# A change to a kernel

A Trainium2 kernel in raw Bass. Each change is traced through the code before it is run; then its result is given, and at the end why.

## The inputs

From the reference program:

~~~python
kernel_name = 'mk_adaln_ffn_d2_seqx_r4_cb9d26'
~~~

The reference program's inputs, by name, type and shape:

~~~text
x: float32 [4, 512, 256]
cond_8: float32 [4, 8]
L0_cond_weight: float32 [8, 256, 256]
L0_cond_mask: float32 [256, 256]
L0_cond_bias: float32 [256]
L0_ffn_router_w: float32 [8, 256]
L0_ffn_expert_weights: float32 [8, 256, 256]
L1_cond_W_base: float32 [256, 256]
L1_cond_b_base: float32 [256]
L1_cond_As: float32 [8, 16, 256]
L1_cond_Bs: float32 [8, 256, 16]
L1_ffn_gate_w: float32 [256, 8]
L1_ffn_exp_gate: float32 [8, 256, 352]
L1_ffn_exp_up: float32 [8, 256, 352]
L1_ffn_exp_down: float32 [8, 352, 256]
L1_ffn_sh_gate: float32 [2, 256, 352]
L1_ffn_sh_up: float32 [2, 256, 352]
L1_ffn_sh_down: float32 [2, 352, 256]
~~~

## The kernel

This version passes the check below. Parts that the changes do not touch are left out, as marked.

~~~python
from contextlib import ExitStack
import concourse.bass as bass
from concourse import mybir
ALU = mybir.AluOpType
ACT = mybir.ActivationFunctionType
AX = mybir.AxisListType
F32 = mybir.dt.float32
F16 = mybir.dt.float16
I32 = mybir.dt.int32
P = 128
HI, LO = 0, 1
PASSES = ((HI, HI), (LO, HI), (HI, LO))
SWB = 64.0
SH0 = SWB
SX = 8.0
SW = 64.0
SWC = 32.0
SH1 = SX * SWC
SA = 512.0
LORA_SCALE = 2.0
EPS_TOPK = 1e-6
FAR = 1e30
def build_program(nc, cond_row, cond_er, xT, x, wc, mask, bias0, router, w0, wbase, bias1, lora_a, lora_b,
                  gate, w1, out):
    _, KT, N = xT.shape
    D = KT * P
    B = cond_er.shape[1]
    G = wc.shape[1]
    E = gate.shape[2]
    S = N // B
    NT = N // P
    TPB = S // P
    PAIRS = E // 2
    PW = 2 * D
    NEXP, WE = w1.shape[1:]
    FT = 3
    F = (WE - FT * D) // (2 * KT)
    FS = [min(P, F - P * f) for f in range(FT)]
    SHARED = NEXP - E
    FLAT = NEXP * WE
    NP = NT
    PIECE = FLAT // NP
    K_TOP = 2
    TILES = (N * K_TOP + E * (P - 1)) // P
    PAD = E // 2
    LOOPS = (TILES - 5) // 2
    TWO = NT // 2
    SF = SHARED * F
    REST = SF % P
    ST = SF // P + 1
    SR = [P] * (ST - 1) + [REST]
    EARLY = 3 * ST
    DOWN = {ST + 1: 0, EARLY - 1: 1, EARLY + 1: 2}
    WARM = 9
    SCALED = {EARLY + 1: (0,), EARLY + 2: (1,), B * ST - 2: (2,), B * ST - 1: (3,)}
    G2 = G - 2
    ROW = 2 * D + 2
    w1_flat = w1.rearrange("p e w -> p (e w)")
    slot_rows = nc.dram_tensor("slot_rows", (TILES * P, ROW), F16).ap()
    results = nc.dram_tensor("results", (P + K_TOP * N, D), F32).ap()
    with ExitStack() as ctx:
        def sb(name, shape, dt, where=ctx):
            return where.enter_context(nc.sbuf_tensor(name, shape, dt))
        def sem(name):
            return ctx.enter_context(nc.semaphore(name))
        def flat(ap):
            return ap.rearrange("p a b -> p (a b)")
        xrow = sb("xrow", [P, NT, ROW], F16)
        hs = sb("hs", [P, 2, KT, N], F16)
        x1 = sb("x1", [P, NT, D], F32)
        w1s = sb("w1s", [P, 2, FLAT], F16)
        wls = sb("wls", [P, B, 2, KT, D], F16)
        rs = sb("rs", [P, 2, 2, KT, E], F16)
        rin = sb("rin", [P, 2, KT, E], F32)
        ycol = sb("ycol", [P, B * G], F32)
        ercol = sb("ercol", [P, B], F32)
        b_in = sb("b_in", [P, 2, KT], F32)
        b_sc = sb("b_sc", [P, 2, KT], F32)
        ident = sb("ident", [P, P], F32)
        ident16 = sb("ident16", [P, P], F16)
        before = sb("before", [P, P], F16)
        ones16 = sb("ones16", [P, P], F16)
        zrow = sb("zrow", [P, ROW], F16)
        rank_e = sb("rank_e", [P, E], F32)
        tile_no = sb("tile_no", [1, TILES, E], F32)
# ... lines 86 to 93 left out
        st = sb("st", [P, 9, NT], F32)
        M1, K1, M2, SUM, S2, REC, BIAS, W1, W2 = (st[:, i, :] for i in range(9))
        cnt = sb("cnt", [P, E], I32)
        scan = sb("scan", [P, 2, PAD + E], F32)
        base = sb("base", [P, E], F32)
        idx = sb("idx", [P, 2, NT], I32)
        tef = sb("tef", [1, TILES], F32)
        te = sb("te", [1, TILES], I32)
        te4 = sb("te4", [1, LOOPS, 4], I32)
        exp_warm = sb("exp_warm", [1, 1], F32)
        warm = sb("warm", [P, 512], F16)
        xs = xrow[:, :, 0:2 * D].rearrange("p t (a k n) -> p t a k n", a=2, k=KT)
        place = xrow[:, :, 2 * D:ROW].bitcast(I32)
        l0 = ExitStack()
        w0s = sb("w0s", [P, 2, KT, E * D], F16, l0)
        first = ExitStack()
        wbs = sb("wbs", [P, B, 2, KT, D], F16, first)
        mask_in = sb("mask_in", [P, KT * D], F32, first)
        wacc = sb("wacc", [P, B, KT * D], F32, first)
        first.close()
        second = ExitStack()
        piece = sb("piece", [P, 2, PIECE], F32, second)
        la = sb("la", [P, D], F32, second)
        lb = sb("lb", [P, D], F32, second)
        lbw = sb("lbw", [P, 2, D], F32, second)
        wb_in = sb("wb_in", [P, KT * D], F32, second)
        wl = sb("wl", [P, 2, KT * D], F32, second)
        second.close()
        l0.close()
        sil = sb("sil", [P, 2, S], F32)
        prod = sb("prod", [P, 2, S], F32)
        rows = sb("rows", [P, 2, ROW], F16)
        rT = sb("rT", [P, 2, 2, KT, P], F16)
        ract = sb("ract", [P, 2, 2, F], F16)
        aT = sb("aT", [P, 2, FT, 2, P], F16)
        yb = sb("yb", [P, 2, D], F32)
        yg = [sb("yg", [P, K_TOP, TPB, D], F32)[:],
              wls[:].rearrange("p b a k d -> p (b a k d)").bitcast(F32).rearrange("p (k t d) -> p k t d", k=K_TOP, t=TPB)]
        acts = sb("acts", [P, 2, ST, 2, S], F16)
        ids = sb("ids", [P, 2], I32)
        wc_in = x1[:].rearrange("p a b -> p (a b)").rearrange("p (g w) -> p g w", g=G)
        w0_in = [w1s[:, hl, FLAT - (n + 1) * 2 * KT * PW:FLAT - n * 2 * KT * PW].bitcast(F32)
                 .rearrange("p (k w) -> p k w", k=KT) for hl in range(2) for n in range(2)]
        x_in = [w1s[:, hl, FLAT - 4 * KT * PW - (n + 1) * 2 * KT * S:FLAT - 4 * KT * PW - n * 2 * KT * S].bitcast(F32)
                .rearrange("p (k w) -> p k w", k=KT) for hl in range(2) for n in range(2)]
        diag_at = FLAT - 4 * KT * PW - 4 * KT * S - 2 * 2 * G * P
        diag = w1s[:, HI, diag_at:diag_at + 2 * 2 * G * P].bitcast(F32).rearrange("p (b g m) -> p b g m", b=2, g=G)
        bank = [ctx.enter_context(nc.psum_tensor(f"bank{i}", [P, 512], F32)) for i in range(8)]
        bank16 = [b[:].bitcast(F16) for b in bank]
        names = (
            "s_y",
            "s_mask",
            "s_small",
            "s_xm",
            "s_lw",
            "s_zero",
            "s_const",
            "s_pool",
            "s_dve",
            "s_warm",
            "s_diag",
            "s_wbp",
            "s_wacc",
            "s_wbhi",
            "s_wblo",
            "s_xhi",
            "s_xlo",
            "s_rsp",
            "s_bsc",
            "s_h",
            "s_hhi",
            "s_hlo",
            "s_w0hi",
            "s_w0sc",
            "s_w0lo",
            "s_log",
# ... lines 170 to 213 left out
            "s_scaled",
            "s_add1",
            "s_cmb",
            "s_out",
        )
        sm = {n: sem(n) for n in names}
# ... lines 220 to 227 left out
        SMALL = 16 * 5
        block = ctx.enter_context(nc.Block())
        def w_gu(hl, k, g, f):
            full = SF - REST
            o = k * 2 * SF + (g * full + f * P if f < ST - 1 else 2 * full)
            return w1s[:, hl, o:o + (P if f < ST - 1 else 2 * REST)]
        def w_dn(hl, f):
            o = KT * 2 * SF + f * D
            return w1s[0:SR[f], hl, o:o + D]
        def chunk(c, hl):
            return xs[:, c * TPB:(c + 1) * TPB, hl].rearrange("p t k n -> p k t n")
        def side(i):
            return (i + i // EARLY) % 2
        def h_bank(i):
            return bank[(i + 4) % 6 if i < B * KT else 4 + i % 2]
        def turned():
            return bank[6][:, 0:2 * D].rearrange("p (t k n) -> p t k n", t=2, k=KT)
        def known(i):
            return not isinstance(i, int) or 0 <= i < TILES
        def again(i):
            return not isinstance(i, int) or i >= 2
        def landed(i, par):
            return i * 8 + (16 - 8 * par)
        def run_tiles(eng, step, ahead):
            for s in range(-2, 3):
                step(s, s % 2)
            pairs = (TILES - 3 - ahead) // 2
            with eng.Fori(0, pairs) as j:
                step(j * 2 + 3, 1)
                step(j * 2 + 4, 0)
            for s in range(3 + 2 * pairs, TILES + 1):
                step(s, s % 2)
        @block.sync
        def _(sp):
            sp.dma_start(ycol[:], cond_row.partition_broadcast(P).rearrange("p a n -> p (a n)")).then_inc(sm["s_y"], 16)
            for i in range(4):
                sp.dma_start(wc_in[:, 2 * i:2 * i + 2, :], wc[:, 2 * i:2 * i + 2, :]).then_inc(s_wc[i], 16)
            sp.dma_start(mask_in[:], mask).then_inc(sm["s_mask"], 16)
            sp.dma_start(b_in[:, 0], bias0).then_inc(sm["s_small"], 16)
            sp.dma_start(b_in[:, 1], bias1).then_inc(sm["s_small"], 16)
            sp.dma_start(rin[:, 0], router).then_inc(sm["s_small"], 16)
            sp.dma_start(rin[:, 1], gate).then_inc(sm["s_small"], 16)
            sp.dma_start(ercol[:], cond_er).then_inc(sm["s_small"], 16)
            for c in range(B):
                sp.dma_start(x_in[c], xT[:, :, c * S:(c + 1) * S]).then_inc(s_xin[c], 16)
            for c in range(B):
                sp.dma_start(w0_in[c], w0[:, :, c * PW:(c + 1) * PW]).then_inc(s_w0in[c], 16)
            sp.wait_ge(sm["s_wacc"], 3)
            sp.wait_ge(sm["s_wbp"], 1)
            sp.dma_start(x1[:], x).then_inc(sm["s_xm"], 16)
            sp.wait_ge(sm["s_h"], B * KT)
            sp.dma_start(la[:], lora_a).then_inc(sm["s_lw"], 16)
            sp.dma_start(lb[:], lora_b).then_inc(sm["s_lw"], 16)
            sp.dma_start(wb_in[:], wbase).then_inc(sm["s_lw"], 16)
            for i in range(NP):
                if i >= 2:
                    sp.wait_ge(sm["s_pclo"], i - 1)
                sp.dma_start(piece[:, i % 2], w1_flat[:, i * PIECE:(i + 1) * PIECE]).then_inc(s_piece[i], 16)
                if i == 0:
                    sp.wait_ge(sm["s_const"], 1)
                if i >= 2:
                    first, end = ((i + n - 2) * TILES // (NP - 2) for n in range(2))
                    sp.dma_start(slot_rows[first * P:end * P, :].rearrange("(i p) w -> p i w", p=P),
                                 zrow[:].unsqueeze(1).to_broadcast([P, end - first, ROW])).then_inc(sm["s_zero"], 16)
            def load(i, par):
                sp.dma_start(rows[:, par], slot_rows[bass.ds(i * P, P), :]).then_inc(s_row[par], 16)
            def step(s, par):
                if known(s + 4):
                    sp.wait_ge(sm["s_ra"], s + 3)
                    load(s + 4, par)
                if known(s):
                    if again(s):
                        sp.wait_ge(s_put[par], landed(s - 2, par))
                    sp.dma_start(ids[:, par:par + 1].bitcast(F16),
                                 slot_rows[bass.ds(s * P, P), 2 * D:ROW]).then_inc(s_ids[par], 16)
            sp.wait_ge(sm["s_scat"], 16 * K_TOP * NT)
            load(0, 0)
            load(1, 1)
            run_tiles(sp, step, 4)
            sp.wait_ge(s_put[0], 16 * ((TILES + 1) // 2))
            sp.wait_ge(s_put[1], 16 * (TILES // 2))
            for c in range(B):
                if c >= 2:
                    sp.wait_ge(sm["s_cmb"], (c - 1) * TPB)
                for k in range(K_TOP):
                    at = P + k * N + c * S
                    sp.dma_start(yg[c % 2][:, k], results[at:at + S, :].rearrange("(t p) d -> p t d", p=P)
                                 ).then_inc(s_yg[c], 16)
            for t in range(0, NT, 2):
                sp.wait_ge(sm["s_acc"], t + 2)
                sp.wait_ge(sm["s_cmb"], t + 2)
                sp.dma_start(out[:, t:t + 2], x1[:, t:t + 2]).then_inc(sm["s_out"], 16)
            sp.wait_ge(sm["s_out"], 16 * TWO)
        @block.gpsimd
        def _(pool):
            done = [0]
            def link(ins):
                done[0] += 1
                ins.then_inc(sm["s_pool"], 1)
                pool.wait_ge(sm["s_pool"], done[0])
            link(nc.gpsimd.memset(ident[:], 0.0))
            link(nc.gpsimd.affine_select(out=ident[:], in_=ident[:], compare_op=ALU.not_equal, fill=1.0, base=0,
                                         pattern=[[-1, P]], channel_multiplier=1))
            nc.gpsimd.memset(zrow[:, 0:2 * D], 0.0)
            nc.gpsimd.iota(zrow[:, 2 * D:ROW].bitcast(I32), [[0, 1]], base=0, channel_multiplier=1)
            nc.gpsimd.iota(place, [[P, NT], [0, 1]], base=P, channel_multiplier=1)
            nc.gpsimd.iota(rank_e[:], [[-1, E]], base=E, channel_multiplier=0, allow_small_or_imprecise_dtypes=True)
            nc.gpsimd.iota(tile_no[:], [[1, TILES], [0, E]], base=0, channel_multiplier=0,
                           allow_small_or_imprecise_dtypes=True)
            nc.gpsimd.memset(scan[:], 0.0)
            nc.gpsimd.memset(sel16[:], 0.0)
            link(nc.gpsimd.memset(ones16[:], 1.0))
            nc.gpsimd.affine_select(out=ident16[:], in_=ones16[:], compare_op=ALU.is_equal, fill=0.0, base=0,
                                    pattern=[[-1, P]], channel_multiplier=1)
            nc.gpsimd.affine_select(out=before[:], in_=ones16[:], compare_op=ALU.is_gt, fill=0.0, base=0,
                                    pattern=[[1, P]], channel_multiplier=-1).then_inc(sm["s_const"], 1)
            def x_lo(c):
                pool.wait_ge(sm["s_xhi"], c + 1)
                nc.gpsimd.tensor_tensor(chunk(c, LO), x_in[c].rearrange("p k (t n) -> p k t n", n=P),
                                        chunk(c, HI), ALU.subtract).then_inc(sm["s_xlo"], 1)
            for c in range(B):
                x_lo(c)
            for j in range(PAIRS):
                pool.wait_ge(sm["s_w0sc"], j + 1)
                nc.gpsimd.tensor_tensor(w0s[:, LO, :, j * PW:(j + 1) * PW], w0_in[j],
                                        w0s[:, HI, :, j * PW:(j + 1) * PW], ALU.subtract).then_inc(sm["s_w0lo"], 1)
            for i in range(NP):
                pool.wait_ge(sm["s_pcsc"], i + 1)
                nc.gpsimd.tensor_tensor(w1s[:, LO, i * PIECE:(i + 1) * PIECE], piece[:, i % 2],
                                        w1s[:, HI, i * PIECE:(i + 1) * PIECE], ALU.subtract).then_inc(sm["s_pclo"], 1)
            pool.wait_ge(sm["s_zero"], 16 * (NP - 2))
            pool.wait_ge(sm["s_idx"], 1)
            for k in range(K_TOP):
                if k:
                    pool.wait_ge(sm["s_scat"], 16 * NT)
                    link(nc.gpsimd.iota(place, [[P, NT], [0, 1]], base=P + N, channel_multiplier=1))
                for t in range(NT):
                    if not k:
                        pool.wait_ge(sm["s_rows"], t + 1)
                    pool.indirect_dma_start(slot_rows, bass.IndirectOffsetOnAxis(idx[:, k, t:t + 1], 0),
                                            xrow[:, t], None).then_inc(sm["s_scat"], 16)
            for i in range(TILES):
                q = i % 2
                if i >= 1:
                    pool.wait_ge(s_put[1 - q], landed(i - 1, 1 - q))
                pool.wait_ge(s_ids[q], landed(i, q))
                pool.wait_ge(sm["s_ry"], i + 1)
                pool.indirect_dma_start(results, bass.IndirectOffsetOnAxis(ids[:, q:q + 1], 0),
                                        yb[:, q], None).then_inc(s_put[q], 16)
            for t in range(NT):
                c, q = t // TPB, t % TPB
                if t % TPB == 0 and c != B - 1:
                    pool.wait_ge(sm["s_acc"], (c + 1) * TPB)
                pool.wait_ge(sm["s_scaled"], t + 1)
                nc.gpsimd.tensor_tensor(x1[:, t], x1[:, t], yg[c % 2][:, 0, q], ALU.add).then_inc(sm["s_add1"], 1)
        @block.scalar
        def _(act):
            def h_hi(layer, c):
                act.wait_ge(sm["s_bsc"], 1)
                for o in range(KT):
                    i = layer * B * KT + c * KT + o
                    act.wait_ge(sm["s_h"], i + 1)
                    nc.scalar.activation(hs[:, HI, o, c * S:(c + 1) * S], h_bank(i)[:], ACT.Identity,
                                         bias=b_sc[:, layer, o:o + 1]).then_inc(sm["s_hhi"], 1)
            def x_hi(c):
                act.wait_ge(s_xin[c], 16)
                nc.scalar.activation(chunk(c, HI), x_in[c].rearrange("p k (t n) -> p k t n", n=P),
                                     ACT.Copy).then_inc(sm["s_xhi"], 1)
            def wb_hi(b):
                act.wait_ge(sm["s_wacc"], b + 1)
                nc.scalar.activation(flat(wbs[:, b, HI]), wacc[:, b], ACT.Copy).then_inc(sm["s_wbhi"], 1)
            def w0_hi(j):
                act.wait_ge(s_w0in[j], 16)
                nc.scalar.activation(w0s[:, HI, :, j * PW:(j + 1) * PW], w0_in[j], ACT.Copy,
                                     scale=SW).then_inc(sm["s_w0hi"], 1)
                act.wait_ge(sm["s_w0hi"], j + 1)
                nc.scalar.activation(w0_in[j], w0_in[j], ACT.Copy, scale=SW).then_inc(sm["s_w0sc"], 1)
            act.wait_ge(sm["s_y"], 16)
            act.wait_ge(sm["s_pool"], 2)
            for g in range(G):
                for b in range(2):
                    nc.scalar.activation(diag[:, b, g], ident[:], ACT.Copy,
                                         scale=ycol[:, (2 + b) * G + g:(2 + b) * G + g + 1]).then_inc(sm["s_diag"], 1)
            act.wait_ge(sm["s_small"], SMALL)
            nc.scalar.activation(rs[:, :, HI], rin[:], ACT.Copy, scale=SW).then_inc(sm["s_rsp"], 1)
            x_hi(0)
            x_hi(1)
# ... lines 415 to 428 left out
            def exps(n, tiles, scale):
                act.wait_ge(sm["s_exq"], n + 1)
                nc.scalar.activation(ex[:, tiles], ex[:, tiles], ACT.Exp, scale=scale).then_inc(sm["s_exp"], 1)
# ... lines 432 to 434 left out
            def add_bias(t):
                nc.scalar.activation(x1[:, t], x1[:, t], ACT.Identity, bias=BIAS[:, t:t + 1]).then_inc(sm["s_bias"], 1)
            def tr_hi(m):
                act.wait_ge(sm["s_tr"], m + 1)
                nc.scalar.activation(xs[:, 2 * m:2 * m + 2, HI], turned(), ACT.Copy, scale=SX).then_inc(sm["s_trhi"], 1)
            def copy_rows(c, tiles=(0, TPB - 1)):
                for t in range(c * TPB + tiles[0], c * TPB + tiles[1] + 1):
                    act.wait_ge(sm["s_rt"], t + 1)
                    nc.scalar.activation(xrow[:, t, 0:2 * D], bank16[4 + t % 2][:, 0:2 * D],
                                         ACT.Copy).then_inc(sm["s_rows"], 1)
            def split_piece(i):
                act.wait_ge(s_piece[i], 16)
                nc.scalar.activation(w1s[:, HI, i * PIECE:(i + 1) * PIECE], piece[:, i % 2], ACT.Copy,
                                     scale=SW).then_inc(sm["s_pchi"], 1)
                act.wait_ge(sm["s_pchi"], i + 1)
                nc.scalar.activation(piece[:, i % 2], piece[:, i % 2], ACT.Copy, scale=SW).then_inc(sm["s_pcsc"], 1)
            def wl_hi(b):
                act.wait_ge(sm["s_wlf"], b + 1)
                nc.scalar.activation(flat(wls[:, b, HI]), wl[:, b % 2], ACT.Copy).then_inc(sm["s_wlhi"], 1)
            for m in range(TWO):
                if m == 1:
# ... lines 456 to 476 left out
            def shared_act(i):
                c, f, p = i // ST, i % ST, side(i)
                M = SR[f]
                gate = bank[2 * p][0:P] if f < ST - 1 else bank[2 * p][REST:2 * REST]
                if i == 0:
                    tr_hi(TWO - 1)
# ... lines 483 to 493 left out
                if f == 0 and c >= 2:
                    act.wait_ge(sm["s_dn"], (c - 1) * TPB)
                nc.scalar.activation(acts[0:M, c % 2, f, HI], prod[0:M, p], ACT.Copy).then_inc(sm["s_ahi"], 1)
            for i in range(EARLY):
                shared_act(i)
                if i == ST + 1:
                    exps(2, slice(0, NT), 1.0 / (SH1 * SW))
            def step(s, par):
                i, q = s + 1, 1 - par
                if known(i):
                    act.wait_ge(sm["s_rg"], i + 1)
                    if again(i):
                        act.wait_ge(sm["s_rprod"], i - 1)
                    nc.scalar.activation(sil[:, q, 0:F], bank[2 * q][:, 0:F], ACT.Silu,
                                         scale=1.0 / (SH1 * SW)).then_inc(sm["s_rsil"], 1)
                    act.wait_ge(sm["s_rprod"], i + 1)
                    if again(i):
                        act.wait_ge(sm["s_rc"], i - 1)
                    nc.scalar.activation(ract[:, q, HI], prod[:, q, 0:F], ACT.Copy).then_inc(sm["s_rhi"], 1)
                i = s - 1
                if known(i):
                    act.wait_ge(sm["s_rd"], i + 1)
                    if again(i):
                        act.wait_ge(s_put[q], landed(i - 2, q))
                    nc.scalar.activation(yb[:, q], bank[6 + q][:, 0:D], ACT.Copy).then_inc(sm["s_ry"], 1)
            act.wait_ge(sm["s_prod"], EARLY)
            run_tiles(act, step, 1)
            act.wait_ge(sm["s_rprod"], TILES)
            for i in range(EARLY, B * ST):
                shared_act(i)
                for c in SCALED.get(i, ()):
                    act.wait_ge(s_yg[c], 16 * K_TOP)
                    act.wait_ge(sm["s_w1"], 1)
                    for t in range(c * TPB, (c + 1) * TPB):
                        y = yg[c % 2][:, 0, t % TPB]
                        nc.scalar.activation(y, y, ACT.Copy, scale=W1[:, t:t + 1]).then_inc(sm["s_scaled"], 1)
        @block.vector
        def _(dve):
            done = [0]
            def link(ins):
                done[0] += 1
                ins.then_inc(sm["s_dve"], 1)
                dve.wait_ge(sm["s_dve"], done[0])
            def h_lo(layer, c):
                for o in range(KT):
                    i = layer * B * KT + c * KT + o
                    dve.wait_ge(sm["s_hhi"], i + 1)
                    nc.vector.scalar_tensor_tensor(hs[:, LO, o, c * S:(c + 1) * S], h_bank(i)[:],
                                                   b_sc[:, layer, o:o + 1], hs[:, HI, o, c * S:(c + 1) * S],
                                                   ALU.add, ALU.subtract).then_inc(sm["s_hlo"], 1)
            def masked(b):
                src = bank[7][:] if b == 3 else wacc[:, b]
                nc.vector.scalar_tensor_tensor(wacc[:, b], src, SWB, mask_in[:], ALU.mult,
                                               ALU.mult).then_inc(sm["s_wacc"], 1)
            def wb_lo(b):
                dve.wait_ge(sm["s_wbhi"], b + 1)
                nc.vector.tensor_tensor(flat(wbs[:, b, LO]), wacc[:, b], flat(wbs[:, b, HI]),
                                        ALU.subtract).then_inc(sm["s_wblo"], 1)
            nc.vector.memset(warm[:], 0.0).then_inc(sm["s_warm"], 1)
            dve.wait_ge(sm["s_y"], 16)
            for g in range(G):
                if g % 2 == 0:
                    dve.wait_ge(s_wc[g // 2], 16)
                for b in range(2):
                    y = ycol[:, b * G + g:b * G + g + 1]
                    if g == 0:
                        ins = nc.vector.tensor_scalar(wacc[:, b], wc_in[:, g], y, None, ALU.mult)
                    else:
                        dve.wait_ge(sm["s_dve"], done[0] - 1)
                        ins = nc.vector.scalar_tensor_tensor(wacc[:, b], wc_in[:, g], y, wacc[:, b], ALU.mult, ALU.add)
                    ins.then_inc(sm["s_dve"], 1)
                    done[0] += 1
# ... lines 566 to 574 left out
            nc.vector.scalar_tensor_tensor(rs[:, :, LO].rearrange("p a k e -> p a (k e)"),
                                           rin[:].rearrange("p a k e -> p a (k e)"), SW,
                                           rs[:, :, HI].rearrange("p a k e -> p a (k e)"),
                                           ALU.mult, ALU.subtract).then_inc(sm["s_rsp"], 1)
            wb_lo(1)
            for g in range(G2, G):
# ... lines 581 to 583 left out
                else:
                    link(nc.vector.scalar_tensor_tensor(wacc[:, 2], wc_in[:, g], y, wacc[:, 2], ALU.mult, ALU.add))
            dve.wait_ge(sm["s_wbp"], 1)
            link(nc.vector.tensor_tensor(wacc[:, 2], wacc[:, 2], bank[6][:], ALU.add))
            masked(2)
            masked(3)
# ... lines 590 to 593 left out
            def each(a, tiles):
                return a[:, tiles].unsqueeze(2).to_broadcast([P, tiles.stop - tiles.start, E])
            def per_expert(a):
                return a.unsqueeze(1).to_broadcast([P, NT, E])
            def top(src, best, onehot, tiles):
                h = tiles.stop - tiles.start
                link(nc.vector.tensor_reduce(best[:, tiles], src, AX.X, ALU.max))
                link(nc.vector.tensor_tensor(t1[:, tiles], src, each(best, tiles), ALU.is_equal))
                link(nc.vector.tensor_tensor(t1[:, tiles], t1[:, tiles],
                                             rank_e[:].unsqueeze(1).to_broadcast([P, h, E]), ALU.mult))
                link(nc.vector.tensor_reduce(K1[:, tiles], t1[:, tiles], AX.X, ALU.max))
                link(nc.vector.tensor_tensor(onehot[:, tiles], t1[:, tiles], each(K1, tiles), ALU.is_equal))
            def largest(tiles):
                top(lg[:, tiles], M1, oh1, tiles)
                nc.vector.tensor_tensor(ex[:, tiles], lg[:, tiles], each(M1, tiles),
                                        ALU.subtract).then_inc(sm["s_exq"], 1)
            def second(tiles):
                link(nc.vector.scalar_tensor_tensor(t2[:, tiles], oh1[:, tiles], -FAR, lg[:, tiles], ALU.mult, ALU.add))
                top(t2[:, tiles], M2, oh2, tiles)
                link(nc.vector.tensor_tensor(t1[:, tiles], oh1[:, tiles], oh2[:, tiles], ALU.add))
            def shares0(half, tiles):
                dve.wait_ge(sm["s_exp"], half + 1)
                link(nc.vector.tensor_tensor(t1[:, tiles], ex[:, tiles], t1[:, tiles], ALU.mult))
                link(nc.vector.tensor_reduce(S2[:, tiles], t1[:, tiles], AX.X, ALU.add))
                link(nc.vector.tensor_reduce(SUM[:, tiles], ex[:, tiles], AX.X, ALU.add))
                link(nc.vector.scalar_tensor_tensor(S2[:, tiles], SUM[:, tiles], EPS_TOPK, S2[:, tiles], ALU.mult,
                                                    ALU.add))
                link(nc.vector.reciprocal(REC[:, tiles], S2[:, tiles]))
                link(nc.vector.tensor_scalar(REC[:, tiles], REC[:, tiles], 1.0 / (SH0 * SW), None, ALU.mult))
                link(nc.vector.tensor_tensor(coef[:, tiles], t1[:, tiles], each(REC, tiles), ALU.mult))
                link(nc.vector.tensor_tensor(t1[:, tiles], t1[:, tiles], coef[:, tiles], ALU.mult))
                link(nc.vector.tensor_reduce(S2[:, tiles], t1[:, tiles], AX.X, ALU.add))
                link(nc.vector.reciprocal(SUM[:, tiles], SUM[:, tiles]))
                nc.vector.scalar_tensor_tensor(BIAS[:, tiles], S2[:, tiles], SH0 * SW, SUM[:, tiles], ALU.mult,
                                               ALU.mult).then_inc(sm["s_r0"], 1)
            def take_logits(layer, half, tiles):
                dve.wait_ge(sm["s_log"], 4 if layer else half + 1)
                at = bank[6 + layer][:, tiles.start * E:tiles.stop * E].rearrange("p (t e) -> p t e", e=E)
                ins = nc.vector.tensor_copy(lg[:, tiles], at)
                ins.then_inc(sm["s_lg"], 1)
                dve.wait_ge(sm["s_lg"], 2 * layer + half + 1)
            HALVES = [slice(0, NT // 2), slice(NT // 2, NT)]
            ALL = slice(0, NT)
# ... lines 637 to 642 left out
            def tr_lo(m):
                dve.wait_ge(sm["s_trhi"], m + 1)
                nc.vector.scalar_tensor_tensor(xs[:, 2 * m:2 * m + 2, LO], turned(), SX, xs[:, 2 * m:2 * m + 2, HI],
                                               ALU.mult, ALU.subtract).then_inc(sm["s_trlo"], 1)
            def lora_scaled(b):
                if b >= 2:
                    dve.wait_ge(sm["s_lora"], b - 1)
                nc.vector.tensor_scalar(lbw[:, b % 2], lb[:], ercol[:, b:b + 1], LORA_SCALE * SWC, ALU.mult,
                                        ALU.mult).then_inc(sm["s_lbw"], 1)
            def wl_sum(b):
                dve.wait_ge(sm["s_lora"], b + 1)
                nc.vector.scalar_tensor_tensor(wl[:, b % 2], wb_in[:], SWC, bank[7][:], ALU.mult,
                                               ALU.add).then_inc(sm["s_wlf"], 1)
                if b + 1 < B:
                    lora_scaled(b + 1)
            def wl_lo(b):
                dve.wait_ge(sm["s_wlhi"], b + 1)
                nc.vector.tensor_tensor(flat(wls[:, b, LO]), wl[:, b % 2], flat(wls[:, b, HI]),
                                        ALU.subtract).then_inc(sm["s_wllo"], 1)
            dve.wait_ge(sm["s_lw"], 48)
            lora_scaled(0)
            for m in range(TWO):
# ... lines 665 to 668 left out
                for j in range(PAIRS):
                    n = 2 * (m * PAIRS + j)
                    for h in range(2):
                        e = 2 * j + h
                        for a in range(2):
# ... lines 674 to 676 left out
                            if e:
                                dve.wait_ge(sm["s_comb"], 2 * n + 2 * h + a - 1)
                            nc.vector.scalar_tensor_tensor(x1[:, t], bank[(n + a) % 4][:, h * D:(h + 1) * D],
                                                           coef[:, t, e:e + 1], x1[:, t], ALU.mult,
                                                           ALU.add).then_inc(sm["s_comb"], 1)
                    if m == 0 and j == 0:
                        h_lo(0, 3)
# ... lines 684 to 698 left out
            def shares1():
                dve.wait_ge(sm["s_exp"], 3)
                link(nc.vector.tensor_tensor(t1[:], oh1[:], oh2[:], ALU.add))
                link(nc.vector.tensor_tensor(t1[:], ex[:], t1[:], ALU.mult))
                link(nc.vector.tensor_reduce(S2, t1[:], AX.X, ALU.add))
                link(nc.vector.reciprocal(REC, S2))
                link(nc.vector.tensor_scalar(REC, REC, 1.0 / (SA * SW), None, ALU.mult))
                link(nc.vector.tensor_tensor(coef[:], t1[:], each(REC, ALL), ALU.mult))
                link(nc.vector.tensor_tensor(t1[:], oh1[:], coef[:], ALU.mult))
                link(nc.vector.tensor_reduce(W1, t1[:], AX.X, ALU.add))
                link(nc.vector.tensor_tensor(t1[:], oh2[:], coef[:], ALU.mult))
                nc.vector.tensor_reduce(W2, t1[:], AX.X, ALU.add).then_inc(sm["s_w1"], 1)
                dve.wait_ge(sm["s_w1"], 1)
            def groups():
                dve.wait_ge(sm["s_rank"], 1)
                link(nc.vector.tensor_scalar(cnt[:], bank[6][:, NT * E:NT * E + E], float(P - 1), None, ALU.add))
                link(nc.vector.tensor_scalar(cnt[:], cnt[:], 7, None, ALU.arith_shift_right))
                link(nc.vector.tensor_copy(scan[:, 0, PAD:], cnt[:]))
                for i, d in enumerate((1, 2, 4)):
                    a, b = scan[:, i % 2], scan[:, (i + 1) % 2]
                    link(nc.vector.tensor_tensor(b[:, PAD:], a[:, PAD:], a[:, PAD - d:PAD - d + E], ALU.add))
                upto = scan[:, 1, PAD:]
                link(nc.vector.tensor_tensor(base[:], upto, cnt[:], ALU.subtract))
            def slots():
                rank = bank[6][:, 0:NT * E].rearrange("p (t e) -> p t e", t=NT)
                link(nc.vector.scalar_tensor_tensor(t2[:], per_expert(base[:]), float(P), rank, ALU.mult, ALU.add))
                link(nc.vector.tensor_tensor(t1[:], oh1[:], t2[:], ALU.mult))
                link(nc.vector.tensor_reduce(W1, t1[:], AX.X, ALU.add))
                link(nc.vector.tensor_tensor(t1[:], oh2[:], t2[:], ALU.mult))
                link(nc.vector.tensor_reduce(W2, t1[:], AX.X, ALU.add))
                nc.vector.tensor_copy(idx[:], st[:, 7:9]).then_inc(sm["s_idx"], 1)
            def tile_experts():
                link(nc.vector.tensor_tensor(tile_no[:], tile_no[:],
                                             scan[0:1, 1, PAD:].unsqueeze(1).to_broadcast([1, TILES, E]), ALU.is_ge))
                link(nc.vector.tensor_reduce(tef[:], tile_no[:], AX.X, ALU.add))
                link(nc.vector.tensor_scalar(tef[:], tef[:], float(E - 1), float(WE), ALU.min, ALU.mult))
                link(nc.vector.tensor_scalar(te[:], tef[:], float(SHARED * WE), None, ALU.add))
                for n, first_tile in enumerate((2, 3, 5, 6)):
                    tiles = te[:, first_tile:first_tile + 2 * LOOPS - 1:2]
                    ins = nc.vector.tensor_copy(te4[:, :, n], tiles)
                ins.then_inc(sm["s_idx"], 1)
            def combine(t):
                c, q = t // TPB, t % TPB
                dve.wait_ge(sm["s_add1"], t + 1)
                nc.vector.scalar_tensor_tensor(x1[:, t], yg[c % 2][:, 1, q], W2[:, t:t + 1], x1[:, t],
                                               ALU.mult, ALU.add).then_inc(sm["s_cmb"], 1)
            def shared_dve(i):
                c, f, p = i // ST, i % ST, side(i)
                M = SR[f]
                up = bank[2 * p + 1][0:M] if f < ST - 1 else bank[2 * p][0:M]
                dve.wait_ge(sm["s_sil"], i + 1)
                if i >= 2:
                    dve.wait_ge(sm["s_alo"], i - 1)
                    dve.wait_ge(sm["s_ahi"], i - 1)
                nc.vector.scalar_tensor_tensor(prod[0:M, p], up, SA / (SH1 * SW), sil[0:M, p], ALU.mult,
                                               ALU.mult).then_inc(sm["s_prod"], 1)
                if i == 1:
                    h_lo(1, B - 1)
                dve.wait_ge(sm["s_ahi"], i + 1)
                nc.vector.tensor_tensor(acts[0:M, c % 2, f, LO], prod[0:M, p], acts[0:M, c % 2, f, HI],
                                        ALU.subtract).then_inc(sm["s_alo"], 1)
            def accumulate(c, tiles=()):
                if c == B - 1:
                    dve.wait_ge(sm["s_cmb"], NT)
                for q in range(TPB):
                    t = c * TPB + q
                    dve.wait_ge(sm["s_dn"], t + 1)
                    nc.vector.scalar_tensor_tensor(x1[:, t], bank[4 + q][:, 0:D], 1.0 / (SA * SW), x1[:, t],
                                                   ALU.mult, ALU.add).then_inc(sm["s_acc"], 1)
                    if tiles:
                        combine(tiles[q])
            tr_lo(TWO - 1)
            for i in range(EARLY):
                shared_dve(i)
                if i == 2:
# ... lines 774 to 785 left out
            def step(s, par):
# ... lines 787 to 804 left out
                if known(i):
# ... lines 806 to 809 left out
                    dve.wait_ge(sm["s_rhi"], i + 1)
                    nc.vector.tensor_tensor(ract[:, q, LO], prod[:, q, 0:F], ract[:, q, HI],
                                            ALU.subtract).then_inc(sm["s_rlo"], 1)
            dve.wait_ge(sm["s_ahi"], EARLY)
            run_tiles(dve, step, 2)
            shares1()
            t = 0
            for i in range(EARLY, B * ST):
                shared_dve(i)
                if i in DOWN:
                    accumulate(DOWN[i], range(TPB))
                    t = TPB
                elif TPB <= t < 2 * TPB:
                    combine(t)
                    combine(t + 1)
# ... lines 825 to 829 left out
        def _(pe):
            def group(out_ap, terms, s=None):
                for i, (l, r) in enumerate(terms):
                    mm = nc.tensor.matmul(out_ap, l, r, start=(i == 0), stop=(i == len(terms) - 1))
                if s is not None:
                    mm.then_inc(sm[s], 1)
                return mm
# ... lines 837 to 848 left out
            def project(layer, c):
                w = wbs if layer == 0 else wls
                for o in range(KT):
                    i = layer * B * KT + c * KT + o
                    if i >= 6:
                        pe.wait_ge(sm["s_hlo"], i - 5 if i < B * KT else i - 1)
                    group(h_bank(i)[:].rearrange("p (t n) -> p t n", n=P),
                          [(w[:, c, a, k, o * P:(o + 1) * P], xs[:, c * TPB:(c + 1) * TPB, b, k])
                           for k in range(KT) for a, b in PASSES], "s_h")
            def logits(layer, c):
                pe.wait_ge(sm["s_hlo"], (layer * B + c + 1) * KT)
                for t in range(c * TPB, (c + 1) * TPB):
                    mm = group(bank[6 + layer][:, t * E:(t + 1) * E],
                               [(hs[:, a, k, t * P:(t + 1) * P], rs[:, layer, b, k, :])
                                for k in range(KT) for a, b in PASSES])
                if c % 2 == 1:
                    mm.then_inc(sm["s_log"], 1)
# ... lines 866 to 874 left out
            def lora(b):
                pe.wait_ge(sm["s_lbw"], b + 1)
                if b >= 1:
                    pe.wait_ge(sm["s_wlf"], b)
                for k in range(KT):
                    mm = nc.tensor.matmul(bank[7][:, k * D:(k + 1) * D], la[:, k * P:(k + 1) * P], lbw[:, b % 2],
                                          start=True, stop=True)
                mm.then_inc(sm["s_lora"], 1)
            def transposes(m):
                pe.wait_ge(sm["s_comb"], (m + 1) * 2 * E)
                if m == 0:
                    pe.wait_ge(sm["s_bias"], 2)
                    pe.wait_ge(sm["s_lg"], 2)
                else:
                    pe.wait_ge(sm["s_trlo"], m)
                for a in range(2):
                    for k in range(KT):
                        o = (a * KT + k) * P
                        mm = nc.tensor.transpose(bank[6][:, o:o + P], x1[:, 2 * m + a, k * P:(k + 1) * P], ident[:])
                mm.then_inc(sm["s_tr"], 1)
            def token_rows(c, tiles):
                for t in range(c * TPB + tiles[0], c * TPB + tiles[1] + 1):
                    if t >= c * TPB + 2:
                        pe.wait_ge(sm["s_rows"], t - 1)
                    for a in range(2):
                        for k in range(KT):
                            o = (a * KT + k) * P
                            mm = nc.tensor.transpose(bank16[4 + t % 2][:, o:o + P], hs[:, a, k, t * P:(t + 1) * P],
                                                     ident16[:])
                    mm.then_inc(sm["s_rt"], 1)
            def layer1_input(c):
                pe.wait_ge(sm["s_trlo"], (c + 1) * TPB // 2)
                pe.wait_ge(sm["s_wllo"], c + 1)
                if c >= 1:
                    pe.wait_ge(sm["s_rows"], c * TPB)
                project(1, c)
            for m in range(TWO):
                for j in range(PAIRS):
# ... lines 913 to 931 left out
                    if m >= 3 and m % 2 == 1:
# ... lines 933 to 938 left out
                        if j == 3:
# ... lines 940 to 942 left out
                            token_rows(c, (2, 3))
            def down(c, parts=(range(ST),)):
                for part in parts:
                    pe.wait_ge(sm["s_alo"], c * ST + part[-1] + 1)
                    for q in range(TPB):
                        if part[0] == 0:
                            if c == 0:
                                pe.wait_ge(sm["s_rows"], NT)
                                pe.wait_ge(sm["s_idx"], 1)
                            else:
                                pe.wait_ge(sm["s_acc"], (c - 1) * TPB + q + 1)
                        for f in part:
                            for n, (a, b) in enumerate(PASSES):
                                mm = nc.tensor.matmul(bank[4 + q][:, 0:D],
                                                      acts[0:SR[f], c % 2, f, a, q * P:(q + 1) * P], w_dn(b, f),
                                                      start=(f == 0 and n == 0), stop=(f == ST - 1 and n == 2))
                        if part[-1] == ST - 1:
                            mm.then_inc(sm["s_dn"], 1)
            def gate_up(i, between=None):
                c, f, p = i // ST, i % ST, side(i)
                if i == 0:
                    pe.wait_ge(sm["s_pclo"], -(-SHARED * WE // PIECE))
                if i >= 2:
                    pe.wait_ge(sm["s_prod"], i - 1)
                else:
                    pe.wait_ge(sm["s_comb"], NT * E - 4 + 4 * i)
                for g in range(2 if f < ST - 1 else 1):
                    if g and between is not None:
                        transposes(between)
                    mm = group(bank[2 * p + g][0:P if f < ST - 1 else 2 * REST],
                               [(w_gu(a, k, g, f), hs[:, b, k, c * S:(c + 1) * S])
                                for k in range(KT) for a, b in PASSES])
                mm.then_inc(sm["s_gu"], 1)
            def ranks():
                pe.wait_ge(sm["s_sel"], 1)
                sel = sel16[:].rearrange("p t e -> p (t e)")
                nc.tensor.matmul(bank[6][:, 0:NT * E], before[:], sel[:, NT * E:], start=True, stop=False)
                for d in range(1, NT):
                    nc.tensor.matmul(bank[6][:, 0:NT * E], ones16[:], sel[:, (NT - d) * E:(2 * NT - d) * E],
                                     start=False, stop=(d == NT - 1))
                for t in range(NT, 2 * NT):
                    mm = nc.tensor.matmul(bank[6][:, NT * E:NT * E + E], ones16[:], sel[:, t * E:(t + 1) * E],
                                          start=(t == NT), stop=(t == 2 * NT - 1))
                mm.then_inc(sm["s_rank"], 1)
            def experts(ap):
                return nc.values_load_multi_w_load_instructions(
                    ap, engines=(nc.tensor.engine,), min_val=SHARED * WE, max_val=(NEXP - 1) * WE,
                    skip_runtime_bounds_check_because="the table's entries are clamped where it is made")[1]
            for i in range(EARLY):
                if i == EARLY - 1:
                    pe.wait_ge(sm["s_idx"], 2)
                    places = experts(te[0:1, 0:5])
# ... lines 995 to 1006 left out
            def step(s, par, down_at, gate_at):
# ... lines 1008 to 1019 left out
                if known(i):
# ... lines 1021 to 1023 left out
                    group(bank[6 + q][:, 0:D],
                          [(aT[0:FS[f], q, f, a], w1s[0:FS[f], b, bass.ds(down_at + (KT * 2 * F + f * D), D)])
                           for f in range(FT) for a, b in PASSES], "s_rd")
                i = s
# ... lines 1028 to 1036 left out
                if known(i):
                    pe.wait_ge(sm["s_rx"], i + 1)
                    for g, done in enumerate(("s_rg", "s_ru")):
                        group(bank[2 * par + g][:, 0:F],
                              [(rT[:, par, a, k], w1s[:, b, bass.ds(gate_at + (k * 2 + g) * F, F)])
                               for k in range(KT) for a, b in PASSES], done)
            pe.wait_ge(sm["s_acc"], TPB + 1)
            for s in range(-2, 3):
                step(s, s % 2, places[s - 1] if s >= 1 else None, places[s + 2])
# ... lines 1046 to 1050 left out
            for s in range(3 + 2 * LOOPS, TILES + 1):
                step(s, s % 2, places[s - 1 - (TILES - 3)], None)
                if s == TILES - 2:
                    gate_up(EARLY)
            pe.wait_ge(sm["s_rcx"], TILES)
            for i in range(EARLY, B * ST):
# ... lines 1057 to 1064 left out
def kernel(x, cond_8, L0_cond_weight, L0_cond_mask, L0_cond_bias, L0_ffn_router_w, L0_ffn_expert_weights,
# ... lines 1066 to 1070 left out
    Bb, S, D = x.shape
    N, KT = Bb * S, D // P
    E, R, _ = L1_cond_As.shape
    F = L1_ffn_exp_gate.shape[2]
    def by_k(a):
        return np.ascontiguousarray(a.reshape(KT, P, -1).transpose(1, 0, 2))
    def swiglu_rows(wg, wu, wd):
        n = wg.shape[0]
        gu = np.concatenate([wg, wu], axis=2).reshape(n, KT, P, 2 * F).transpose(2, 0, 1, 3).reshape(P, n, -1)
        ft = -(-F // P)
        dn = np.zeros((n, ft * P, D), wd.dtype)
        dn[:, :F] = wd
        dn = dn.reshape(n, ft, P, D).transpose(2, 0, 1, 3).reshape(P, n, -1)
        return np.concatenate([gu, dn], axis=2)
    def side_by_side(wg, wu, wd):
        g, u = (w.transpose(1, 0, 2).reshape(D, -1) for w in (wg, wu))
        full = g.shape[1] // P * P
        gu = np.concatenate([g[:, :full], u[:, :full], u[:, full:], g[:, full:]], axis=1)
        dn = np.zeros((full + P, D), wd.dtype)
        dn[:g.shape[1]] = wd.reshape(-1, D)
        return np.concatenate([w.reshape(-1, P, w.shape[1]).transpose(1, 0, 2).reshape(P, -1) for w in (gu, dn)], axis=1)
# ... lines 1092 to 1114 left out
    aps = {n: nc.dram_tensor(n, a.shape, mybir.dt.from_np(a.dtype), kind="ExternalInput").ap()
           for n, a in ins.items()}
    out = nc.dram_tensor("out", (P, N // P, D), F32, kind="ExternalOutput").ap()
# ... lines 1118 to 1121 left out
~~~

## The check

Each version is built for the chip and then run in the instruction-level simulator with its race detector on. The run must end, and the outputs must be finite and agree with the reference within bounds. A version can fail by a data race, a semaphore race, a deadlock, NaN or inf, wrong values, a read of memory that it has not written, or a refusal by the build. The simulator fills memory that was never written with NaN and refuses most reads of bytes that still belong to an earlier tile.

## Change 1, to the kernel above

~~~diff
--- before.py
+++ after.py
@@ -52,7 +52,7 @@
     EARLY = 3 * ST
     DOWN = {ST + 1: 0, EARLY - 1: 1, EARLY + 1: 2}
     WARM = 9
-    SCALED = {EARLY + 1: (0,), EARLY + 2: (1,), B * ST - 2: (2,), B * ST - 1: (3,)}
+    SCALED = {EARLY + 1: (0, 1), B * ST - 2: (2,), B * ST - 1: (3,)}
     G2 = G - 2
     ROW = 2 * D + 2
     w1_flat = w1.rearrange("p e w -> p (e w)")
@@ -127,8 +127,7 @@
         ract = sb("ract", [P, 2, 2, F], F16)
         aT = sb("aT", [P, 2, FT, 2, P], F16)
         yb = sb("yb", [P, 2, D], F32)
-        yg = [sb("yg", [P, K_TOP, TPB, D], F32)[:],
-              wls[:].rearrange("p b a k d -> p (b a k d)").bitcast(F32).rearrange("p (k t d) -> p k t d", k=K_TOP, t=TPB)]
+        yg0 = sb("yg0", [P, K_TOP, TPB, D], F32)
         acts = sb("acts", [P, 2, ST, 2, S], F16)
         ids = sb("ids", [P, 2], I32)
         wc_in = x1[:].rearrange("p a b -> p (a b)").rearrange("p (g w) -> p g w", g=G)
@@ -136,6 +135,9 @@
                  .rearrange("p (k w) -> p k w", k=KT) for hl in range(2) for n in range(2)]
         x_in = [w1s[:, hl, FLAT - 4 * KT * PW - (n + 1) * 2 * KT * S:FLAT - 4 * KT * PW - n * 2 * KT * S].bitcast(F32)
                 .rearrange("p (k w) -> p k w", k=KT) for hl in range(2) for n in range(2)]
+        YW = 2 * K_TOP * TPB * D
+        yg = [yg0[:]] + [w1s[:, HI, FLAT - (n + 1) * YW:FLAT - n * YW].bitcast(F32)
+                         .rearrange("p (k t d) -> p k t d", k=K_TOP, t=TPB) for n in range(B - 1)]
         diag_at = FLAT - 4 * KT * PW - 4 * KT * S - 2 * 2 * G * P
         diag = w1s[:, HI, diag_at:diag_at + 2 * 2 * G * P].bitcast(F32).rearrange("p (b g m) -> p b g m", b=2, g=G)
         bank = [ctx.enter_context(nc.psum_tensor(f"bank{i}", [P, 512], F32)) for i in range(8)]
@@ -307,11 +309,9 @@
             sp.wait_ge(s_put[0], 16 * ((TILES + 1) // 2))
             sp.wait_ge(s_put[1], 16 * (TILES // 2))
             for c in range(B):
-                if c >= 2:
-                    sp.wait_ge(sm["s_cmb"], (c - 1) * TPB)
                 for k in range(K_TOP):
                     at = P + k * N + c * S
-                    sp.dma_start(yg[c % 2][:, k], results[at:at + S, :].rearrange("(t p) d -> p t d", p=P)
+                    sp.dma_start(yg[c][:, k], results[at:at + S, :].rearrange("(t p) d -> p t d", p=P)
                                  ).then_inc(s_yg[c], 16)
             for t in range(0, NT, 2):
                 sp.wait_ge(sm["s_acc"], t + 2)
@@ -379,7 +379,7 @@
                 if t % TPB == 0 and c != B - 1:
                     pool.wait_ge(sm["s_acc"], (c + 1) * TPB)
                 pool.wait_ge(sm["s_scaled"], t + 1)
-                nc.gpsimd.tensor_tensor(x1[:, t], x1[:, t], yg[c % 2][:, 0, q], ALU.add).then_inc(sm["s_add1"], 1)
+                nc.gpsimd.tensor_tensor(x1[:, t], x1[:, t], yg[c][:, 0, q], ALU.add).then_inc(sm["s_add1"], 1)
         @block.scalar
         def _(act):
             def h_hi(layer, c):
@@ -525,7 +525,7 @@
                     act.wait_ge(s_yg[c], 16 * K_TOP)
                     act.wait_ge(sm["s_w1"], 1)
                     for t in range(c * TPB, (c + 1) * TPB):
-                        y = yg[c % 2][:, 0, t % TPB]
+                        y = yg[c][:, 0, t % TPB]
                         nc.scalar.activation(y, y, ACT.Copy, scale=W1[:, t:t + 1]).then_inc(sm["s_scaled"], 1)
         @block.vector
         def _(dve):
@@ -740,7 +740,7 @@
             def combine(t):
                 c, q = t // TPB, t % TPB
                 dve.wait_ge(sm["s_add1"], t + 1)
-                nc.vector.scalar_tensor_tensor(x1[:, t], yg[c % 2][:, 1, q], W2[:, t:t + 1], x1[:, t],
+                nc.vector.scalar_tensor_tensor(x1[:, t], yg[c][:, 1, q], W2[:, t:t + 1], x1[:, t],
                                                ALU.mult, ALU.add).then_inc(sm["s_cmb"], 1)
             def shared_dve(i):
                 c, f, p = i // ST, i % ST, side(i)
~~~

### Trace

1. The diff, hunk by hunk.
 - `SCALED`: key `EARLY + 1` now carries chunks 0 and 1, and key `EARLY + 2` is gone. It touches the scalar engine's tail, `s_yg` and `s_scaled`.
 - `yg`: the list whose second entry viewed `wls` becomes one tensor `yg0`.
 - `YW` and a new `yg`: `yg0[:]` plus three F32 views of the tail of `w1s[:, HI]`.
 - The sync tail: the `s_cmb` wait for `c >= 2` is removed, and the destination is `yg[c]`.
 - The gpsimd add, the scalar scaling and the vector `combine`: `yg[c % 2]` becomes `yg[c]`.

2. Sizes. `bank[7][:]` holds 512 floats and fills `wacc[:, b]`, which has `KT * D` columns, and `D = KT * P`; so KT = 2 and D = 256. `h_bank(i)[:]` is one S-wide row, so S = 512 and TPB = 4. `masked(3)` and the pieces of `x_in` give B = 4, N = 2048, NT = 16. The scan steps (1, 2, 4) with `PAD = E // 2` give E = 8. With PW = 512 and G = 8, `diag_at` is FLAT - 12288.

3. Shape of the new views. `YW = 2 * 2 * 4 * 256` = 4096 halves. Bitcast to F32 that is 2048 floats, and `(k t d)` = 2 * 4 * 256 = 2048, which agrees. `yg[1]` covers FLAT-4096 to FLAT, `yg[2]` FLAT-8192 to FLAT-4096, `yg[3]` FLAT-12288 to FLAT-8192. They are mutually disjoint. `FLAT = 16 * PIECE` is even in halves, so every start is a multiple of 4 bytes, which meets the element-alignment rule in the Trainium skill's SBUF page. `yg0` has the old tensor's shape and stands at the old place in the allocation order, so space is unchanged.

4. Do the views overlap the shared expert's weights, which the tail still reads? `w_gu` reaches at most `KT * 2 * SF` = 4·SF, and `w_dn` reaches 4·SF + ST·256. The routed part begins at `SHARED * WE` = 4·SF + SHARED·768, and ST is at most 3·SHARED because SF is below 384·SHARED (REST is not zero). Since `FS` needs a positive third entry, F is at least 257, so the routed part is 8·WE = 8·(768 + 4F), at least 14368 halves. The views take the last 12288 halves, all inside the routed part. Shared reads of `w1s` cannot meet the DMA.

5. Are routed weights still needed when `yg[1..3]` land? The last reads are in the tensor engine's `step`: gate and up with `bass.ds(gate_at + ...)`, then down with `bass.ds(down_at + ...)` ending in "s_rd". The chain onward:
 - scalar: `act.wait_ge(sm["s_rd"], i + 1)`, then the write of `yb` increments "s_ry";
 - gpsimd: `pool.wait_ge(sm["s_ry"], i + 1)`, then the scatter increments `s_put[q]` by 16;
 - sync: `sp.wait_ge(s_put[0], 16 * ((TILES + 1) // 2))` and `sp.wait_ge(s_put[1], 16 * (TILES // 2))`.

 Tiles alternate parity, so the two waits require every scatter, hence every down group. The Trainium skill's TensorE page states that matmuls start and complete in program order, so the gate and up reads of each tile, and the earlier matmuls of the down group, are finished too. The register-offset reads are therefore all before the first `yg` DMA. A prefetch past the end is cut by `known(i)` at i < TILES. The only later readers on that engine are `gate_up` and `down`, which step 4 places elsewhere.

6. Earlier writers of those bytes. `x_in`, `w0_in` and `diag` shared the tail in layer 0, and `split_piece` overwrote them with the routed weights. The gpsimd subtract for piece 15 reads `w1s[:, HI, ...]` there and writes LO. It must precede the tensor engine's use of LO; that wait is among the left-out lines. On the printed side, gpsimd issues each tile's scatter much later, after `link(... iota(place ...))` on the same strict-FIFO queue, whose own semaphore is waited on. Nothing printed lets piece 15 be outstanding at the tail.

7. Does removing `sp.wait_ge(sm["s_cmb"], (c - 1) * TPB)` expose a buffer? It protected chunk 2 from landing over chunk 0, and chunk 3 over chunk 1. Each chunk now has its own bytes, and the output loop keeps `sp.wait_ge(sm["s_cmb"], t + 2)`, so nothing else relied on it. The eight loads go out back to back; each `s_yg[c]` receives 16 twice, and the reader waits for the full 32.

8. Consumers, chunk 2 as the middle trip. Scalar waits `s_yg[2]` at 32 and `s_w1`, scales `yg[2][:, 0, 0..3]` in place, raising "s_scaled" from 8 to 12. gpsimd waits "s_acc" at 12 and "s_scaled" at t + 1, adds `yg[2][:, 0, q]` and raises "s_add1". Vector waits "s_add1" at t + 1 and reads `yg[2][:, 1, q]`. The half with k = 1 has no direct wait by vector, but both DMAs are inside the 32 that scalar saw, so the chain covers it. For the last trip, c = 3, gpsimd skips "s_acc", and `accumulate(3)` waits "s_cmb" at 16 first. All operands are SBUF F32, legal for the three engines.

9. Could the earlier scaling of chunk 1 close a cycle? At i = EARLY + 1 scalar finishes `shared_act`, then waits `s_yg[0]`, scales 0 to 3, waits `s_yg[1]` and scales 4 to 7. The sync queue reaches those loads after `s_put` alone, and all routed scatters depend on scalar work in `run_tiles`, already issued. `s_w1` is raised by `shares1()` before vector's tail. Vector at EARLY + 1 runs `shared_dve`, then `accumulate(2, range(TPB))` with `combine(0..3)`: it needs "s_add1" up to 4, thus "s_scaled" 4 and "s_acc" 4 (from `accumulate(0)` at ST + 1). Scalar never waits there on what vector does after `shared_dve(EARLY + 1)`. At EARLY + 2, `combine(4)` and `combine(5)` need "s_scaled" 6, now earlier than before, and "s_acc" 8 from `accumulate(1)` at EARLY - 1. The count order 0 to 15 on "s_scaled" is kept.

10. Dropping the `wls` view: `wls` is last read by `project(1, c)` and no longer rewritten, which only removes a dependency. Lines 825 to 829 and parts of `shared_act`, `step` and `kernel` are left out; no printed line there uses a dropped name.

11. Weighing: no fault was found. The riskiest new access is the load into `yg[1..3]` over the routed weights in `w1s`. It is closed by the two `s_put` waits before the loop, together with the 14368-against-12288 bound. The forecast is that this version passes.

Verdict before the run: it passes the check (chance of passing: 92 in 100).

### Result

The version passed the check.

## Why change 1 passed

A near version failed with a data race:

~~~text
RaceCondition: Single-core race (core 0)
WRITE(acts) without proper synchronization with prior op READ(piece) which is Pool instruction #40, but this WRITE is only synchronized with Pool instructions through #39.
Prior Instruction I-314 :  PL TensorTensor wait:S[s_pcsc]>=15 out=[dt.float16@w1s_set+40800:[[43520, 128], [1, 1360]]] in=[dt.float32@piece_set:[[2720, 128], [1, 1360]], dt.float16@w1s_set+19040:[[43520, 128], [1, 1360]]] op=AluOpType.subtract  update:S[s_pclo]++1
[cut]
~~~

From that version to this one:

~~~diff
--- before.py
+++ after.py
@@ -128,4 +128,5 @@
         aT = sb("aT", [P, 2, FT, 2, P], F16)
         yb = sb("yb", [P, 2, D], F32)
+        yg0 = sb("yg0", [P, K_TOP, TPB, D], F32)
         acts = sb("acts", [P, 2, ST, 2, S], F16)
         ids = sb("ids", [P, 2], I32)
@@ -136,6 +137,6 @@
                 .rearrange("p (k w) -> p k w", k=KT) for hl in range(2) for n in range(2)]
         YW = 2 * K_TOP * TPB * D
-        yg = [w1s[:, hl, FLAT - (n + 1) * YW:FLAT - n * YW].bitcast(F32).rearrange("p (k t d) -> p k t d", k=K_TOP, t=TPB)
-              for hl in range(2) for n in range(2)]
+        yg = [yg0[:]] + [w1s[:, HI, FLAT - (n + 1) * YW:FLAT - n * YW].bitcast(F32)
+                         .rearrange("p (k t d) -> p k t d", k=K_TOP, t=TPB) for n in range(B - 1)]
         diag_at = FLAT - 4 * KT * PW - 4 * KT * S - 2 * 2 * G * P
         diag = w1s[:, HI, diag_at:diag_at + 2 * 2 * G * P].bitcast(F32).rearrange("p (b g m) -> p b g m", b=2, g=G)
~~~

The easiest place to break it is the address of `acts`, not the `w1s` views. Tensors opened after `l0.close()` appear to take the bytes that `w0s` and `piece` gave up, in code order; the near run's message, an `acts` write meeting a `piece` read, bears this out. With 43520 = 2 * 21760, `PIECE` = 1360, F = 352 and ST = 6, and assuming no padding, `piece` covers bytes 16384 to 27264 past the start of `w0s`. `yb` ends at 20232. `yg0` takes 2 * 4 * 256 * 4 = 8192 bytes, so `acts` starts at 28424, beyond `piece`.

Without `yg0`, `acts` starts at 20232, inside `piece[:, 0]`. I-314 reads that buffer: `s_pcsc` >= 15 is piece 14, and its output offset 40800 is 21760 + 14 * 1360. Before the shared experts begin, `gate_up` asks only for the first ceil(4352 / 1360) = 4 pieces of `s_pclo`. The message shows the writer ordered only through Pool #39; likely this comes through piece 15's load, which waits for 14 subtracts.

Here `yg0` lies over that part of `piece`, but its loads follow both final `s_put` waits. The rule, that reused bytes need every earlier reader ordered before the new write, comes from the message.

The trace in hindsight. The forecast was right. Step 5 closed the views over the routed weights with the two `s_put` waits, and step 3 kept "at the old place in the allocation order", the fact that matters most, but used it only for space; that `acts` thereby clears `piece` was never traced. Step 4's lower bound of 14368 holds: the recounted routed part is 8 * 2176 = 17408 halves. Step 6 admits a left-out wait, and step 9 takes `accumulate(0)` and `accumulate(1)` from left-out lines. The pass settles those doubts for the simulator only; no chip run is shown.

To carry over. When a change removes or moves a tensor that was allocated over freed space, recompute where every later tensor lands, and check its first writer against the last readers of the bytes it now covers.
